# A change to a kernel

A Trainium2 kernel in raw Bass. Each change is traced through the code before it is run; then its result is given, and at the end why.

## The inputs

From the reference program:

~~~python
kernel_name = 'mk_metaformer_d1_conv_nhwc768_r4_6bacf0'
_drawn_inputs = setup_inputs
def setup_inputs(seed: int=0):
    np.random.seed(seed)
    _w = jnp.asarray
    def _rec_inputs():
        import jax
        import jax.numpy as jnp
        _gk = jax.random.key(seed)
        x = -0.0005963 + 1.001 * jax.random.normal(jax.random.fold_in(_gk, 1), (4, 32, 32, 192), jnp.float32)
        return x
    x = _rec_inputs()
    def _L0_conv_setup():
        import jax, jax.numpy as jnp
        import numpy as np
        B, H, W, DIM, HEADS = (4, 32, 32, 192, 12)
        HD = DIM // HEADS
        key = jax.random.key(seed)
        ks = jax.random.split(key, 5)
        return {'x': jax.random.normal(ks[0], (B, H, W, DIM), jnp.float32), 'qkv_w': jax.random.normal(ks[1], (3 * DIM, DIM), jnp.float32) * 0.02, 'qkv_b': jnp.zeros((3 * DIM,), jnp.float32), 'proj_w': jax.random.normal(ks[2], (DIM, DIM), jnp.float32) * 0.02, 'proj_b': jnp.zeros((DIM,), jnp.float32), 'rel_pos_h': jax.random.normal(ks[3], (2 * H - 1, HD), jnp.float32) * 0.02, 'rel_pos_w': jax.random.normal(ks[4], (2 * W - 1, HD), jnp.float32) * 0.02}
    _L0_conv_all = _L0_conv_setup()
    _L0_conv_in = {k: v for k, v in _L0_conv_all.items() if k in ('qkv_w', 'qkv_b', 'proj_w', 'proj_b', 'rel_pos_h', 'rel_pos_w')}
    del _L0_conv_all
    def _L0_ffn_setup():
        import jax, jax.numpy as jnp
        import numpy as np
        NUM_EXPERT = 8
        TOP_K = 1
        key = jax.random.key(seed)
        ks = jax.random.split(key, 6)
        B, S, D, E, F = (8, 512, 192, 8, 469)
        scale = 0.02
        return {'x': jax.random.normal(ks[0], (B, S, D), dtype=jnp.float32), 'Wg': jax.random.normal(ks[1], (E, D), dtype=jnp.float32) * scale, 'bg': jnp.zeros((E,), dtype=jnp.float32), 'W1': jax.random.normal(ks[2], (E, F, D), dtype=jnp.float32) * scale, 'W2': jax.random.normal(ks[3], (E, F, D), dtype=jnp.float32) * scale, 'W3': jax.random.normal(ks[4], (E, D, F), dtype=jnp.float32) * scale}
    _L0_ffn_all = _L0_ffn_setup()
    _L0_ffn_in = {k: v for k, v in _L0_ffn_all.items() if k in ('Wg', 'bg', 'W1', 'W2', 'W3')}
    del _L0_ffn_all
    return {'x': x, 'L0_conv_qkv_w': _L0_conv_in['qkv_w'], 'L0_conv_qkv_b': _L0_conv_in['qkv_b'], 'L0_conv_proj_w': _L0_conv_in['proj_w'], 'L0_conv_proj_b': _L0_conv_in['proj_b'], 'L0_conv_rel_pos_h': _L0_conv_in['rel_pos_h'], 'L0_conv_rel_pos_w': _L0_conv_in['rel_pos_w'], 'L0_ffn_Wg': _L0_ffn_in['Wg'], 'L0_ffn_bg': _L0_ffn_in['bg'], 'L0_ffn_W1': _L0_ffn_in['W1'], 'L0_ffn_W2': _L0_ffn_in['W2'], 'L0_ffn_W3': _L0_ffn_in['W3']}
def setup_inputs(seed=0):
    import zlib
    import numpy as np
    out = dict(_drawn_inputs(seed))
    spreads = {'L0_conv_qkv_b': (0.0, 0.326), 'L0_conv_proj_b': (0.0, 0.1), 'L0_ffn_bg': (0.0, 0.79)}
    factors = {'L0_conv_qkv_w': 8.0,
     'L0_conv_rel_pos_h': 8.0,
     'L0_conv_rel_pos_w': 8.0,
     'L0_ffn_Wg': 3.602,
     'L0_ffn_W1': 3.376,
     'L0_ffn_W2': 3.343,
     'L0_ffn_W3': 3.348}
    for name, (base, spread) in spreads.items():
        noise = np.random.default_rng([zlib.crc32(name.encode()), seed]).standard_normal(out[name].shape)
        drawn = base * np.exp(spread * noise) if base else spread * noise
        out[name] = jnp.asarray(drawn.astype(out[name].dtype))
    for name, factor in factors.items():
        out[name] = (out[name] * factor).astype(out[name].dtype)
    return out
~~~

## The kernel

This version passes the check below. Parts that the changes do not touch are left out, as marked.

~~~python
from contextlib import ExitStack
import concourse.bass as bass
from concourse import mybir
F32 = mybir.dt.float32
F16 = mybir.dt.float16
I32 = mybir.dt.int32
U32 = mybir.dt.uint32
ALU = mybir.AluOpType
ACT = mybir.ActivationFunctionType
AX = mybir.AxisListType.X
P = 128
B, H, W, D = 4, 32, 32, 192
HEADS, HD = 12, 16
N = H * W
T = B * N
TT = T // P
C = D // 2
BH = B * HEADS
HALF = 512
STEPS = T // HALF
TPS = HALF // P
HS = H // 2
KT = N // P
VW = HD + 1
SCALE = HD ** -0.5
EPS_ATT, EPS_FFN = 1e-6, 1e-5
class Shared:
    pass
class Step:
    def __init__(self, n, group, slot, total, known):
        self.n, self.group, self.slot, self.total, self.known = n, group, slot, total, known
    def before(self, k):
        return not self.known or self.n >= k
    def after(self, k):
        return not self.known or self.n + k < self.total
def steps(engine, total, unroll, body):
    groups = total // unroll
    for j in range(unroll):
        body(Step(j, 0, j, total, True))
    if groups > 2:
        with engine.Fori(1, groups - 1) as g:
            for j in range(unroll):
                body(Step(unroll * g + j, g, j, total, False))
    for n in range(max(unroll, unroll * (groups - 1)), total):
        body(Step(n, n // unroll, n % unroll, total, True))
# ... lines 46 to 49 left out
def project(nc, g):
    R = 2 * H - 1
    GROUPS = 3
    GH = HEADS // GROUPS
    X_CHUNKS = ((0, 4), (4, 8), (8, 16), (16, 32))
    ROOTS = ((0, 4), (4, 16), (16, 32))
# ... lines 56 to 58 left out
    with ExitStack() as ctx:
        sb = lambda name, shape, dt=F32: ctx.enter_context(nc.sbuf_tensor(name, shape, dt))
        sem = lambda name: ctx.enter_context(nc.semaphore(name))
        w = [sb("qkv_w_top", [P, 3 * D]), sb("qkv_w_tail", [P, 3 * D])]
        w_hi = [sb("w_hi_top", [P, 3 * D], F16), sb("w_hi_tail", [P, 3 * D], F16)]
        w_lo = [sb("w_lo_top", [P, 3 * D], F16), sb("w_lo_tail", [P, 3 * D], F16)]
        bias, bias16 = sb("qkv_bias", [1, 3 * D]), sb("qkv_bias_parts", [P, 3 * D], F16)
        ones = sb("ones_rows", [P, HALF], F16)
        stats = sb("stats", [P, TT, 6])
        mean, shift = sb("mean", [P, TT]), sb("shift", [P, TT])
        var, rstd, tmp = sb("var", [P, TT]), sb("rstd", [P, TT]), sb("tmp", [P, TT])
# ... lines 70 to 82 stand in the diff
        w_loaded, bias_loaded, ident_loaded, table_loaded = sem("w_loaded"), sem("bias_loaded"), sem("ident_loaded"), sem("table_loaded")
        stats_done, chain, root, root_done = sem("stats_done"), sem("att_chain"), sem("att_root"), sem("att_root_done")
        warm_set, shift_done, w_hi_done, w_split = sem("warm_set"), sem("shift_done"), sem("w_hi_done"), sem("w_split")
        bias_cleared, bias_hi_done, bias_split, v_sb_ones = sem("bias_cleared"), sem("bias_hi_done"), sem("bias_split"), sem("v_sb_ones")
        ones_set = sem("ones_set")
# ... lines 88 to 95 left out
        def parts(m):
# ... lines 97 to 125 left out
        def _(sp):
# ... lines 127 to 172 left out
            def normalize(n):
                pool.wait_ge(shift_done, 2 if n < 4 else 3)
                if n >= 2:
                    pool.wait_ge(xt_ps_ready, 2 * n - 2)
                for i in range(TPS):
                    t = n * TPS + i
                    nc.gpsimd.tensor_scalar(xn[:, n % 2, i, :], g.x_sb[:, t, :], rstd[:, t:t + 1], shift[:, t:t + 1],
                                            ALU.mult, ALU.add).then_inc(xn_next, 1)
# ... lines 181 to 274 left out
            def take_root(call):
                at, to = ROOTS[call]
                act.wait_ge(root, 2 * call + 1)
                nc.scalar.activation(rstd[:, at:to], var[:, at:to], ACT.Sqrt).then_inc(root_done, 1)
# ... lines 279 to 334 left out
            def transposes(n):
                j = n % 2
                if n == 0:
                    pe.wait_ge(xn_first, TPS)
                else:
                    pe.wait_ge(xn_next, TPS * n)
                    pe.wait_ge(xt_lo_ready, 2 * n)
                for i in range(TPS):
                    last = nc.tensor.transpose(ps[:, T_PS, i * P:(i + 1) * P], xn[:, j, i, 0:P], g.ident[:])
                last.then_inc(xt_ps_ready, 1)
                for i in range(TPS):
                    last = nc.tensor.transpose(ps[0:64, T_PS + 1, i * P:(i + 1) * P], xn[:, j, i, P:D], g.ident[:])
                last.then_inc(xt_ps_ready, 1)
# ... lines 348 to 404 left out
    q_hi, q_lo, k_hi, k_lo = (g.qk_split[i, part, bass.ds(slot * D + head * HD, HD), :] for i in range(2) for part in range(2))
    for at, src in ((0, k_hi), (K_LO, k_lo), (LOWER, k_hi)):
# ... lines 407 to 409 left out
        for at, src in ((0, (q_hi, q_lo)[i]), (LOWER, (q_lo, q_hi)[i])):
# ... lines 411 to 415 left out
        for part in range(2):
# ... lines 417 to 425 left out
def attention(nc, g):
    SLOTS = B
# ... lines 428 to 432 left out
    BANKS = 3
    MAX_AT, TURNED_AT, TURN = 8, 13, 2 * KT + 2
    HIGH = HD + 2 * HS
    with ExitStack() as ctx:
        sb = lambda name, shape, dt=F32: ctx.enter_context(nc.sbuf_tensor(name, shape, dt))
        sem = lambda name: ctx.enter_context(nc.semaphore(name))
        q_side, k_side, loaded, consts_loaded = g.q_side, g.k_side, g.loaded, g.att_consts_loaded
# ... lines 440 to 447 left out
        max_ps = [ctx.enter_context(nc.psum_tensor(f"max_ps{i}", [P, N], F32)) for i in range(2)]
        ring_ps = [ctx.enter_context(nc.psum_tensor(f"ring_ps{i}", [P, HALF], F32)) for i in range(BANKS)]
        out_ps = ctx.enter_context(nc.psum_tensor("out_ps", [P, QN], F32))
# ... lines 451 to 466 left out
        def slot(s, ahead=0):
            return (s.slot + ahead) % SLOTS
        def head(s, ahead=0):
            return s.group + (s.slot + ahead) // SLOTS
# ... lines 471 to 491 left out
        def _(pool):
# ... lines 493 to 518 left out
            def split_top(c):
                whole = g.weights[:, (c + 1) * FP:(c + 1) * FP + F]
                split_step(nc.gpsimd.tensor_copy(g.w_top[:, c, 0, 0:F], whole))
                split_step(nc.gpsimd.tensor_tensor(g.w_top[:, c, 1, 0:F], whole, g.w_top[:, c, 0, 0:F], ALU.subtract))
            by_channel = [w.rearrange("e k f -> k e f") for w in (g.w1_t, g.w2_t)]
            TAILS_FROM, TOPS_FROM = 4, 24
            for part in range(2):
                for j in range(2):
                    pool.wait_ge(g.rel_stored[part][j], 16 * (HEADS // 4))
            def load_tail(c):
                for half in range(2):
                    pool.dma_start(g.weights[half * TAIL:(half + 1) * TAIL, c * FP:c * FP + F],
# ... lines 531 to 538 stand in the diff
                    split_tail(c)
                if TOPS_FROM + LEAD <= n < TOPS_FROM + LEAD + 2 * EXPERTS:
                    c = n - TOPS_FROM - LEAD
                    pool.wait_ge(top_loaded[c % LEAD], 16 * (c // LEAD + 1))
                    split_top(c)
                if TAILS_FROM <= n < TAILS_FROM + 2 * EXPERTS:
                    load_tail(n - TAILS_FROM)
                if TOPS_FROM <= n < TOPS_FROM + 2 * EXPERTS:
# ... lines 547 to 550 left out
        def _(pe):
            pe.wait_ge(consts_loaded, 16 * 2 * SLOTS)
            pe.wait_ge(ident_cast, 1)
            def raw_scores(n, j, t, reused):
                if reused:
                    pe.wait_ge(tile_max, KT * n + t - 1)
                for quarter in (0, 2, 1, 3):
                    at = quarter // 2 * LOWER
                    keys = slice(quarter * QN, (quarter + 1) * QN)
                    last = nc.tensor.matmul(max_ps[t % 2][:, keys], q_side[j][at:at + HIGH, quarter, t * P:(t + 1) * P],
                                            k_side[j][at:at + HIGH, keys], start=True, stop=True, skip_group_check=True, tile_position=(at, 0))
                last.then_inc(raw_ready, 1)
            def bank_free(s, at):
                at, back = at - BANKS, 0
                while True:
                    if at < 0:
                        at, back = at + TURN, 1
# ... lines 568 to 587 left out
            def weighted_values(n, j, u):
                pe.wait_ge(exp_done, 2 * KT * n + GROUP * u + GROUP)
                for i in range(2):
                    tile = 2 * u + i
                    for quarter in range(QUARTERS):
                        queries = slice(quarter % 2 * QN, (quarter % 2 + 1) * QN)
                        last = nc.tensor.matmul(out_ps[quarter * 2 * HD:(quarter + 1) * 2 * HD, :], values[j][:, tile, :],
# ... lines 595 to 643 left out
        def _(act):
# ... lines 645 to 656 left out
            def step(s):
                for u in range(PAIR_TILES):
                    for i in range(GROUP):
# ... lines 660 to 662 left out
                        act.wait_ge(scores_ready, 2 * KT * s.n + k + 1)
                        nc.scalar.activation(probs[:, u % 2 * GROUP + i, :], ring_ps[turn_of(k) % BANKS][:], ACT.Exp).then_inc(exp_done, 1)
                        if u == 0 and i == 3 and s.before(1):
                            copy_out(s.n - 1, s.before(2))
                        if k + 1 == MAX_AT and s.after(1):
                            copy_max(s.n + 1, slot(s, 1), head(s, -1) + 1 if s.before(1) else None)
            steps(act, BH, SLOTS, step)
            copy_out(BH - 1, True)
        @block.vector
        def _(dve):
            def take_max(n, j, t, reused):
                dve.wait_ge(raw_ready, KT * n + t + 1)
# ... lines 675 to 688 stand in the diff
                for t in range(tiles):
                    take_max(n, n, t, False)
            def step(s):
                for u in range(PAIR_TILES):
                    for i in range(2):
                        if u == 0 and s.after(1):
                            take_max(s.n + 1, slot(s, 1), 6 + i, False)
# ... lines 696 to 704 stand in the diff
CHUNKS = [(c * FC, min(FC, F - c * FC)) for c in range(-(-F // FC))]
FFN_TILES = T // FT + EXPERTS - 1
SLOTS_ALL = FFN_TILES * FT
SG = SLOTS_ALL // P
TAIL = D - P
FP = 472
ROW_PART = 2 * P
AT_X = ROW_PART
ROW = AT_X + D
# ... lines 714 to 894 stand in the diff
    tt, stt = nc.vector.tensor_tensor, nc.vector.scalar_tensor_tensor
    tt(tmp, stats[:, :, 1], stats[:, :, 4], ALU.subtract).then_inc(chain, 1)
    tt(mean, stats[:, :, 1], stats[:, :, 4], ALU.add).then_inc(chain, 1)
    stt(var, stats[:, :, 2], eps * D, stats[:, :, 5], ALU.add, ALU.add).then_inc(chain, 1)
    dve.wait_ge(chain, LINKS * calls + 3)
    stt(tmp, tmp, 0.25, tmp, ALU.mult, ALU.mult).then_inc(chain, 1)
    dve.wait_ge(chain, LINKS * calls + 4)
    stt(var, var, 1.0 / D, tmp, ALU.mult, ALU.add).then_inc(root, 1)
    dve.wait_ge(root, 2 * calls + 1)
    dve.wait_ge(root_done, calls + 1)
    nc.vector.reciprocal(rstd, rstd).then_inc(chain, 1)
    dve.wait_ge(chain, LINKS * calls + 5)
    tt(tmp, rstd, rstd, ALU.mult).then_inc(chain, 1)
    dve.wait_ge(chain, LINKS * calls + 6)
    stt(tmp, tmp, -0.5, var, ALU.mult, ALU.mult).then_inc(chain, 1)
    dve.wait_ge(chain, LINKS * calls + 7)
    stt(rstd, tmp, 1.5, rstd, ALU.add, ALU.mult).then_inc(root, 1)
    dve.wait_ge(root, 2 * calls + 2)
    stt(shift, mean, -0.5, rstd, ALU.mult, ALU.mult).then_inc(shift_done, 1)
ROUTE_TABLES = {"tri": [P, P], "ones": [P, P], "expert": [P, EXPERTS, TT], "run": [P, EXPERTS, TT], "fills": [P, EXPERTS, T // FT],
                "tile_no": [P, FFN_TILES, EXPERTS], "group_no": [P, TT, SG], "lane_no": [P, P], "tile": [P, TT], "lane_of": [P, 1]}
def route(nc, g):
    E = EXPERTS
    FULL = T // FT
    LT = 8
    with ExitStack() as ctx:
        sb = lambda name, shape, dt=F32: ctx.enter_context(nc.sbuf_tensor(name, shape, dt))
        sem = lambda name: ctx.enter_context(nc.semaphore(name))
        tri, ones, expert, run, fills, tile_no, group_no, lane_no, tile, lane_of = (g.route_tables[name] for name in ROUTE_TABLES)
        best, which, hot, cand = sb("best", [P, TT]), sb("which", [P, TT]), sb("hot", [P, E, TT], F16), sb("cand", [P, TT, E])
        total, upto, place = sb("total", [P, E, TT]), sb("upto", [P, E, TT]), sb("place", [P, E, TT])
        over, tiles, ends, before = sb("over", [P, E, FULL]), sb("tiles", [P, E]), sb("ends", [P, E]), sb("before_", [P, E])
        passed, experts_f, slot_f, slot = sb("passed", [P, FFN_TILES, E]), sb("experts_f", [P, FFN_TILES]), sb("slot_f", [P, TT]), sb("slot", [P, TT], I32)
        group_i, group, lane = sb("group_i", [P, TT], I32), sb("group", [P, TT]), sb("lane", [P, TT])
# ... lines 929 to 932 left out
        found_ps = ctx.enter_context(nc.psum_tensor("found_ps", [P, HALF], F32))
        chain, hot_ready, counted = sem("route_chain"), sem("hot_ready"), sem("counted")
# ... lines 935 to 937 left out
        def _(pe):
# ... lines 939 to 943 left out
            for t in range(TT):
                if t % LT == 0:
                    pe.wait_ge(placed, t // LT + 1)
                last = nc.tensor.matmul(found_ps[:, 0:2 * SG], in_lane[:, t, :], by_group[:, t, :, :], start=(t == 0), stop=(t == TT - 1))
# ... lines 948 to 1003 left out
def experts(nc, g):
    with ExitStack() as ctx:
        sb = lambda name, shape, dt=F32: ctx.enter_context(nc.sbuf_tensor(name, shape, dt))
        sem = lambda name: ctx.enter_context(nc.semaphore(name))
        NC = len(CHUNKS)
        w_top, w_tail = sb("w_top", [P, S, 2, 2, FP], F16), sb("w_tail", [P, S, 2, FP], F16)
        w3 = sb("w3", [FC, S, NC, D])
        rows = g.slot_rows
        parts_of = lambda j: rows[:, j, 0:AT_X].bitcast(F16)
        tt = sb("slot_t", [P, S, 4, FT], F16)
# ... lines 1014 to 1016 left out
        psum = lambda name, shape, dt=F32: ctx.enter_context(nc.psum_tensor(name, shape, dt))
        t_ps = psum("slot_ps", [P, 2 * HALF], F16)
# ... lines 1019 to 1030 left out
        def _(pool):
# ... lines 1032 to 1051 left out
        def _(pe):
            def transposes(n, group, j, reused):
                pe.wait_ge(rows_loaded[j], 16 * (group + 1))
                if reused:
                    pe.wait_ge(t_copied, n)
                for c in range(4):
                    last = nc.tensor.transpose(t_ps[:, c * FT:(c + 1) * FT], parts_of(j)[:, c * P:(c + 1) * P], g.ident16[:])
                last.then_inc(t_ready, 1)
            def hidden(j, h):
                hi_top, hi_tail, lo_top, lo_tail = (tt[:, j, c, :] for c in range(4))
                for k in range(NC):
# ... lines 1063 to 1068 left out
                    last = nc.tensor.matmul(out, w_tail[:, j, h, some], lo_tail, start=False, stop=True, skip_group_check=True)
                last.then_inc(h_ready, 1)
            def output(n, j, reused):
                pe.wait_ge(hid_done, n + 1)
                pe.wait_ge(w3_taken, 2 * n + 2)
                if reused:
                    pe.wait_ge(y_added, n)
                for k, (at, size) in enumerate(CHUNKS):
                    last = nc.tensor.matmul(y_ps[:, 0:D], hid[0:size, j, k, :], w3[0:size, j, k, :], start=(k == 0), stop=(k == NC - 1))
                last.then_inc(y_ready, 1)
            transposes(0, 0, 0, False)
            def step(s):
                j = s.slot % S
                pe.wait_ge(top_taken, s.n + 1)
                pe.wait_ge(tail_taken, s.n + 1)
                pe.wait_ge(t_copied, s.n + 1)
# ... lines 1085 to 1095 stand in the diff
        def _(act):
            def copy_t(n, j, reused):
                act.wait_ge(t_ready, n + 1)
                if reused:
                    act.wait_ge(h_ready, 2 * (n - S + 1))
                nc.scalar.activation(tt[:, j].rearrange("p c t -> p (c t)"), t_ps[:, 0:4 * FT], ACT.Copy).then_inc(t_copied, 1)
            copy_t(0, 0, False)
            def step(s):
                act.wait_ge(h_ready, 2 * s.n + 1)
                if s.before(S):
                    act.wait_ge(hid_done, s.n - S + 1)
# ... lines 1107 to 1112 left out
        def _(dve):
            def add_residual(n, j, stores):
                dve.wait_ge(y_ready, n + 1)
                if stores is not None:
                    dve.wait_ge(y_stored[j], 16 * stores)
                nc.vector.tensor_tensor(y[:, j], y_ps[:, 0:D], rows[:, j, AT_X:ROW], ALU.add).then_inc(y_added, 1)
            tops = g.w_top.rearrange("p (e h) q f -> p e (h q f)", h=2)
            tails = g.w_tail.rearrange("p (e h) f -> p e (h f)", h=2)
            def take_hidden(e, j):
                nc.vector.tensor_copy(w_top[:, j:j + 1].rearrange("p s h q f -> p s (h q f)"), tops[:, bass.ds(e, 1), :]).then_inc(top_taken, 1)
                nc.vector.tensor_copy(w_tail[:, j:j + 1].rearrange("p s h f -> p s (h f)"), tails[:, bass.ds(e, 1), :]).then_inc(tail_taken, 1)
            def take_output(e, j):
                left = F - (NC - 1) * FC
                nc.vector.tensor_copy(w3[:, j:j + 1, 0:NC - 1, :], g.w3[:, bass.ds(e, 1), 0:NC - 1, :]).then_inc(w3_taken, 1)
                nc.vector.tensor_copy(w3[0:left, j:j + 1, NC - 1, :], g.w3[0:left, bass.ds(e, 1), NC - 1, :]).then_inc(w3_taken, 1)
            expert_of = lambda n: dve.value_load(g.tile_expert[0:1, bass.ds(n, 1)], min_val=0, max_val=EXPERTS - 1)
            for n in range(3):
                e = expert_of(n)
                if n < 2:
                    take_hidden(e, n)
# ... lines 1133 to 1145 stand in the diff
                    dve.wait_ge(y_ready, s.n - S + 1)
                nc.vector.tensor_tensor(hid[:, j].rearrange("p k t -> p (k t)"), h_ps[j][1][:],
# ... lines 1148 to 1153 stand in the diff
    import numpy as np
    r = np.arange(HS)
    tile, row, col = np.meshgrid(np.arange(KT), np.arange(P // HS), np.arange(HS), indexing="ij")
    row = (tile % 2 * (P // HS) + row).reshape(1, N)
    col = col.reshape(1, N)
    hot = np.concatenate([row == r[:, None], col == r[:, None]])
    return np.concatenate([hot, hot, np.ones((1, N), bool)]).astype(np.float16)
def constants():
    import numpy as np
    f = np.float32
    E = EXPERTS
# ... lines 1165 to 1180 left out
def build(nc, ins, out):
    g = Shared()
    g.ident_dram, g.head_mask_dram, g.key_rows_dram = ins["ident"], ins["head_mask"], ins["key_rows"]
    g.route_dram = {name: ins[name] for name in ROUTE_TABLES}
    g.x_tiles = ins["x"].rearrange("(t p) d -> p t d", p=P)
    g.qkv_wt, g.qkv_b, g.rel_tables = ins["qkv_wt"], ins["qkv_b"], [ins["rel_h"], ins["rel_w"]]
    g.proj_wt, g.proj_b, g.gate_wt, g.gate_b = ins["proj_wt"], ins["proj_b"], ins["gate_wt"], ins["gate_b"]
    g.w1_t, g.w2_t, g.w3_t = ins["w1_t"], ins["w2_t"], ins["w3_t"]
    g.out_rows = out
    g.qk_split = nc.dram_tensor("qk_split", [2, 2, B * D, N], F16, kind="Internal").ap()
    g.rel_split = nc.dram_tensor("rel_split", [2, 2, H, HEADS, B, N], F16, kind="Internal").ap()
    g.token_rows = nc.dram_tensor("token_rows", [T, ROW], F32, kind="Internal").ap()
    g.token_tiles = g.token_rows.rearrange("(t p) d -> p t d", p=P)
    with ExitStack() as ctx:
# ... lines 1195 to 1205 stand in the diff
        g.w_tail = g.weights[:, TOPS:].bitcast(F16).rearrange("p (c f) -> p c f", f=FP)
        with ExitStack() as attention_ctx:
            sb = lambda name, shape, dt=F32: attention_ctx.enter_context(nc.sbuf_tensor(name, shape, dt))
            g.v_sb = sb("v_sb", [P, BH, KT, VW])
            g.q_side = [sb(f"q_side{j}", [ROWS, 4, N], F16) for j in range(B)]
            g.k_side = [sb(f"k_side{j}", [ROWS, N], F16) for j in range(B)]
            g.loaded = [attention_ctx.enter_context(nc.semaphore(f"loaded{j}")) for j in range(B)]
            g.att_consts_loaded = attention_ctx.enter_context(nc.semaphore("att_consts_loaded"))
            g.rel_stored = [[attention_ctx.enter_context(nc.semaphore(f"rel_{part}_stored{j}")) for j in range(2)] for part in ("hi", "lo")]
            project(nc, g)
# ... lines 1216 to 1222 stand in the diff
        experts(nc, g)
def kernel(x, L0_conv_qkv_w, L0_conv_qkv_b, L0_conv_proj_w, L0_conv_proj_b, L0_conv_rel_pos_h, L0_conv_rel_pos_w,
           L0_ffn_Wg, L0_ffn_bg, L0_ffn_W1, L0_ffn_W2, L0_ffn_W3):
    import numpy as np
    import concourse.bacc as bacc
# ... lines 1228 to 1246 left out
~~~

## The check

Each version is built for the chip and then run in the instruction-level simulator with its race detector on. The run must end, and the outputs must be finite and agree with the reference within bounds. A version can fail by a data race, a semaphore race, a deadlock, NaN or inf, wrong values, a read of memory that it has not written, or a refusal by the build. The simulator fills memory that was never written with NaN and refuses most reads of bytes that still belong to an earlier tile.

## Change 1, to the kernel above

~~~diff
--- before.py
+++ after.py
@@ -70,13 +70,14 @@
         warm = sb("warm", [P, 1])
         xn = sb("xn", [P, 2, TPS, D])
         xt = [sb("xt_hi_top", [P, 2, HALF], F16), sb("xt_lo_top", [P, 2, HALF], F16), sb("xt_tail", [P, 2, HALF], F16)]
-        k_hi, k_lo = sb("k_hi", [P, 2, 2, HALF], F16), sb("k_lo", [P, 2, 2, HALF], F16)
         table, table_hi, table_lo = sb("table", [P, 2 * R]), sb("table_hi", [P, 2 * R], F16), sb("table_lo", [P, 2 * R])
         head_mask = sb("head_mask", [P, GH])
         t_hi, t_lo = sb("table_blocks_hi", [P, 2, R, GH], F16), sb("table_blocks_lo", [P, 2, R, GH], F16)
         rel_tiles = g.weights[:, 0:2 * B * N].bitcast(F16).rearrange("p (t b n) -> p t b n", t=4, b=B)
+        k_tiles = g.weights[:, 2 * B * N:2 * B * N + 4 * HALF].bitcast(F16)
+        k_hi, k_lo = (k_tiles[:, 4 * HALF * part:4 * HALF * (part + 1)].rearrange("p (s m n) -> p s m n", s=2, m=2) for part in range(2))
         rel = [[rel_tiles[:, 2 * part + j] for j in range(2)] for part in range(2)]
-        stack = g.att_sb[:].rearrange("p n t d -> p (n t d)").bitcast(F16).rearrange("p (g n) -> p g n", g=GROUPS)
+        stack = g.att_sb[:].rearrange("p t d -> p (t d)").bitcast(F16).rearrange("p (g n) -> p g n", g=GROUPS)
         ps = ctx.enter_context(nc.psum_tensor("project_ps", [P, 8, HALF], F32))
         T_PS, QK_PS, V_PS = 0, 2, 5
         x_loaded = [sem(f"x_loaded{c}") for c in range(len(X_CHUNKS))]
@@ -531,8 +532,14 @@
                                    by_channel[c % 2][P:D, c // 2]).then_inc(tail_loaded[c % LEAD], 16)
             def load_top(c):
                 pool.dma_start(g.weights[:, (c + 1) * FP:(c + 1) * FP + F], by_channel[c % 2][0:P, c // 2]).then_inc(top_loaded[c % LEAD], 16)
+            consts = [(g.route_tables[name][:], g.route_dram[name]) for name in ROUTE_TABLES]
+            for w, src, bias in ((g.proj_w, g.proj_wt, g.proj_b), (g.gate_w, g.gate_wt, g.gate_b)):
+                consts += [(w[0][:], src[0:C, :]), (w[1][0:C, :], src[C:D, :]), (w[1][C:C + 1, :], bias)]
+            CONSTS_FROM = BH - 2 - len(consts) // 2
             for n in range(BH):
                 step(Step(n, n // SLOTS, n % SLOTS, BH, True))
+                for dst, src in consts[2 * max(n - CONSTS_FROM, 0):2 * max(n + 1 - CONSTS_FROM, 0)]:
+                    pool.dma_start(dst, src).then_inc(g.gate_loaded, 16)
                 if TAILS_FROM + LEAD <= n < TAILS_FROM + LEAD + 2 * EXPERTS:
                     c = n - TAILS_FROM - LEAD
                     pool.wait_ge(tail_loaded[c % LEAD], 32 * (c // LEAD + 1))
@@ -675,14 +682,14 @@
                 if reused:
                     dve.wait_ge(max_repeated, n - 1)
                 nc.vector.tensor_reduce(neg_max[:, j % 2, t:t + 1], max_ps[t % 2][:], AX, ALU.max, negate=True).then_inc(tile_max, 1)
-            def normalize(n, at, reused):
+            def normalize(n, at, j, reused):
                 dve.wait_ge(turned, n + 1)
                 by_tile = turned_ps.rearrange("p (b q c) -> p q b c", b=2, q=QUARTERS)
                 if reused:
                     dve.wait_ge(att_done, n)
                 nc.vector.reciprocal(recip[:].rearrange("p (q b) -> p q b", b=2), by_tile[:, :, :, HD]).then_inc(recip_done, 1)
                 dve.wait_ge(recip_done, n + 1)
-                dst = g.att_sb[:, at].rearrange("p (q b) d -> p q b d", b=2)
+                dst = g.att_sb[:, j * KT:(j + 1) * KT, bass.ds(HD * at, HD)].rearrange("p (q b) d -> p q b d", b=2)
                 by = recip[:].rearrange("p (q b o) -> p q b o", b=2, o=1).broadcast_to([P, QUARTERS, 2, HD])
                 nc.vector.tensor_tensor(dst, by_tile[:, :, :, 0:HD], by, ALU.mult).then_inc(att_done, 1)
             for n, tiles in ((0, KT), (1, 6)):
@@ -696,9 +703,9 @@
                         if u >= 1 and s.after(2):
                             take_max(s.n + 2, slot(s, 2), 2 * (u - 1) + i, u == 1 and i == 0)
                     if u == 2 and s.before(1):
-                        normalize(s.n - 1, head(s, -1) + slot(s, -1) * HEADS, s.before(2))
+                        normalize(s.n - 1, head(s, -1), slot(s, -1), s.before(2))
             steps(dve, BH, SLOTS, step)
-            normalize(BH - 1, HEADS - 1 + (B - 1) * HEADS, True)
+            normalize(BH - 1, HEADS - 1, B - 1, True)
 FT = 128
 EXPERTS, F = 8, 469
 FC = 118
@@ -714,181 +721,220 @@
 S = 3
 R = 2 * S
 def gate(nc, g):
+    LAG = 3
+    ROOTS = ((0, 2), (2, 4), (4, 6), (6, 7), (7, 8))
+    BANKS, SLOTS = 3, 3
+    CONSTS = 16 * (6 + len(ROUTE_TABLES))
+    ended = {last - 1: r for r, (_, last) in enumerate(ROOTS)}
+    root_of = lambda s: next(r for r, (first, last) in enumerate(ROOTS) if first <= s < last)
     with ExitStack() as ctx:
         sb = lambda name, shape, dt=F32: ctx.enter_context(nc.sbuf_tensor(name, shape, dt))
         sem = lambda name: ctx.enter_context(nc.semaphore(name))
-        w = [sb("proj_w_top", [C, D]), sb("proj_w_bottom", [C + 1, D])]
-        wg = [sb("gate_w_top", [C, EXPERTS]), sb("gate_w_bottom", [C + 1, EXPERTS])]
-        att = sb("att", [P, 2, TPS, D])
+        w, wg = g.proj_w, g.gate_w
         at = [sb("at_top", [C, 2, HALF]), sb("at_bottom", [C + 1, 2, HALF])]
+        tt = [sb("tt_top", [C, 2, HALF]), sb("tt_bottom", [C + 1, 2, HALF])]
         stats = sb("stats2", [P, TT, 6])
         mean, shift = sb("mean2", [P, TT]), sb("shift2", [P, TT])
         var, rstd, tmp = sb("var2", [P, TT]), sb("rstd2", [P, TT]), sb("tmp2", [P, TT])
-        tn = sb("tn", [P, 2, TPS, D])
-        parts = sb("tn_parts", [P, 2, TPS, 2, ROW_PART], F16)
+        tn = sb("tn", [P, SLOTS, TPS, D])
+        parts = sb("tn_parts", [P, SLOTS, TPS, 2, ROW_PART], F16)
+        warm = sb("warm2", [P, 1])
         psum = lambda name, shape: ctx.enter_context(nc.psum_tensor(name, shape, F32))
-        t_ps = [psum(f"at_ps{c}", [C, HALF]) for c in range(2)]
-        p_ps = [psum(f"proj_ps{i}", [P, HALF]) for i in range(4)]
-        g_ps = [psum(f"gate_ps{i}", [P, TPS * EXPERTS]) for i in range(2)]
-        tables_loaded, experts_loaded = sem("tables_loaded"), sem("experts_loaded")
-        loaded, ones_set, att_ready = sem("gate_loaded"), sem("gate_ones"), sem("att_ready")
+        at_ps = [psum(f"at_ps{c}", [C, HALF]) for c in range(2)]
+        tt_ps = [psum(f"tt_ps{c}", [C, HALF]) for c in range(2)]
+        p_ps = [psum(f"proj_ps{i}", [P, HALF]) for i in range(BANKS)]
+        g_ps = psum("gate_ps", [P, TT * EXPERTS])
+        experts_loaded, ones_set, rows_zeroed, warmed = sem("experts_loaded"), sem("gate_ones"), sem("rows_zeroed"), sem("warmed")
         at_ps_ready, at_ready, proj_ready, x1_ready = sem("at_ps_ready"), sem("at_ready"), sem("proj_ready"), sem("x1_ready")
         stats_done, chain = sem("stats2_done"), sem("ffn_chain")
         root, root_done, shift_done, tn_ready = sem("root"), sem("root_done"), sem("shift2_done"), sem("tn_ready")
-        x1_stored, tn_stored = [[sem(f"{what}_stored{j}") for j in range(2)] for what in ("x1", "tn")]
-        tn_hi_done, tn_lo_done, tails_doubled, rows_zeroed = sem("tn_hi_done"), sem("tn_lo_done"), sem("tails_doubled"), sem("rows_zeroed")
+        last_ready = sem("last_tn_ready")
+        tn_hi_done, tn_lo_done, tails_doubled = sem("tn_hi_done"), sem("tn_lo_done"), sem("tails_doubled")
+        x1_stored, tn_stored = sem("x1_stored"), [sem(f"tn_stored{j}") for j in range(SLOTS)]
         tt_ps_ready, tt_ready, gate_ready, gate_copied = sem("tt_ps_ready"), sem("tt_ready"), sem("gate_ready"), sem("gate_copied")
         block = ctx.enter_context(nc.Block())
+        def wait_normalized(engine, s):
+            if s < STEPS - 1:
+                engine.wait_ge(tn_ready, s + 1)
+            else:
+                engine.wait_ge(last_ready, TPS)
         @block.sync
         def _(sp):
-            sp.dma_start(w[0][:], g.proj_wt[0:C, :]).then_inc(loaded, 16)
-            sp.dma_start(w[1][0:C, :], g.proj_wt[C:D, :]).then_inc(loaded, 16)
-            sp.dma_start(w[1][C:C + 1, :], g.proj_b).then_inc(loaded, 16)
-            sp.dma_start(wg[0][:], g.gate_wt[0:C, :]).then_inc(loaded, 16)
-            sp.dma_start(wg[1][0:C, :], g.gate_wt[C:D, :]).then_inc(loaded, 16)
-            sp.dma_start(wg[1][C:C + 1, :], g.gate_b).then_inc(loaded, 16)
-            for name in ROUTE_TABLES:
-                sp.dma_start(g.route_tables[name][:], g.route_dram[name]).then_inc(tables_loaded, 16)
+            load_experts(sp, g, experts_loaded)
             def store_residual(s):
-                sp.wait_ge(x1_ready, 2 * s.n + 2)
-                tiles = bass.ds(TPS * s.n, TPS)
-                sp.dma_start(g.token_tiles[:, tiles, AT_X:ROW], g.x_sb[:, tiles, :]).then_inc(x1_stored[s.slot], 16)
-            steps(sp, STEPS, 2, store_residual)
+                sp.wait_ge(x1_ready, 2 * s + 2)
+                tiles = slice(TPS * s, TPS * (s + 1))
+                sp.dma_start(g.token_tiles[:, tiles, AT_X:ROW], g.x_sb[:, tiles, :]).then_inc(x1_stored, 16)
             def store_normalized(s):
-                sp.wait_ge(tails_doubled, s.n + 1)
-                sp.dma_start(g.token_tiles[:, bass.ds(TPS * s.n, TPS), 0:AT_X],
-                             parts[:, s.slot].rearrange("p t q d -> p t (q d)").bitcast(F32)).then_inc(tn_stored[s.slot], 16)
-            steps(sp, STEPS, 2, store_normalized)
-            for j in range(2):
-                sp.wait_ge(x1_stored[j], 16 * (STEPS // 2))
-                sp.wait_ge(tn_stored[j], 16 * (STEPS // 2))
-            sp.wait_ge(tables_loaded, 16 * len(ROUTE_TABLES))
+                sp.wait_ge(tails_doubled, s + 1)
+                sp.dma_start(g.token_tiles[:, TPS * s:TPS * (s + 1), 0:AT_X],
+                             parts[:, s % SLOTS].rearrange("p t q d -> p t (q d)").bitcast(F32)).then_inc(tn_stored[s % SLOTS], 16)
+            for b in range(STEPS + LAG + 1):
+                if b < STEPS:
+                    store_residual(b)
+                if b >= LAG + 1:
+                    store_normalized(b - LAG - 1)
+            sp.wait_ge(x1_stored, 16 * STEPS)
+            for j in range(SLOTS):
+                sp.wait_ge(tn_stored[j], 16 * len(range(j, STEPS, SLOTS)))
+            sp.wait_ge(experts_loaded, 16 * (EXPERTS + 1))
         @block.gpsimd
         def _(pool):
-            nc.gpsimd.memset(at[1][C:C + 1, :, :], 1.0).then_inc(ones_set, 1)
-            pool.wait_ge(ones_set, 1)
             nc.gpsimd.memset(g.slot_rows[:], 0.0).then_inc(rows_zeroed, 1)
             pool.wait_ge(rows_zeroed, 1)
-            pool.wait_ge(loaded, 96)
-            load_experts(pool, g, experts_loaded)
+            def normalize(s):
+                pool.wait_ge(shift_done, root_of(s) + 1)
+                if s >= SLOTS:
+                    pool.wait_ge(tt_ps_ready, 2 * (s - SLOTS) + 2)
+                    pool.wait_ge(tn_hi_done, s - SLOTS + 1)
+                    pool.wait_ge(tn_lo_done, s - SLOTS + 1)
+                for i in range(TPS):
+                    t = TPS * s + i
+                    last = nc.gpsimd.tensor_scalar(tn[:, s % SLOTS, i, :], g.x_sb[:, t, :], rstd[:, t:t + 1], shift[:, t:t + 1], ALU.mult, ALU.add)
+                last.then_inc(tn_ready, 1)
             def double_tails(s):
-                pool.wait_ge(tn_hi_done, s.n + 1)
-                pool.wait_ge(tn_lo_done, s.n + 1)
-                nc.gpsimd.tensor_copy(parts[:, s.slot, :, :, D:ROW_PART], parts[:, s.slot, :, :, P:D]).then_inc(tails_doubled, 1)
-            for n in range(STEPS):
-                double_tails(Step(n, n // 2, n % 2, STEPS, True))
-            pool.wait_ge(experts_loaded, 16 * (EXPERTS + 1))
+                pool.wait_ge(tn_lo_done, s + 1)
+                both = parts[:, s % SLOTS]
+                nc.gpsimd.tensor_copy(both[:, :, :, D:ROW_PART], both[:, :, :, P:D]).then_inc(tails_doubled, 1)
+            for b in range(2, STEPS + LAG + 1):
+                if b - 2 < STEPS - 1:
+                    normalize(b - 2)
+                if b >= LAG + 1:
+                    double_tails(b - LAG - 1)
         @block.tensor
         def _(pe):
-            pe.wait_ge(loaded, 96)
-            pe.wait_ge(ones_set, 1)
-            def transposes(src, slot, ready):
+            pe.wait_ge(g.gate_loaded, CONSTS)
+            def turn_attention(s):
+                if s:
+                    pe.wait_ge(at_ready, 2 * s)
                 for c in range(2):
                     for i in range(TPS):
-                        last = nc.tensor.transpose(t_ps[c][:, i * P:(i + 1) * P], src[:, slot, i, c * C:(c + 1) * C], g.ident[:])
-                    last.then_inc(ready, 1)
-            pe.wait_ge(att_ready, 1)
-            transposes(att, 0, at_ps_ready)
+                        last = nc.tensor.transpose(at_ps[c][:, i * P:(i + 1) * P], g.att_sb[:, TPS * s + i, c * C:(c + 1) * C], g.ident[:])
+                    last.then_inc(at_ps_ready, 1)
             def project_out(s):
-                pe.wait_ge(at_ready, 2 * s.n + 2)
-                if s.after(1):
-                    pe.wait_ge(att_ready, s.n + 2)
-                    transposes(att, 1 - s.slot, at_ps_ready)
-                if s.before(2):
-                    pe.wait_ge(x1_ready, 2 * s.n - 2)
+                pe.wait_ge(at_ready, 2 * s + 2)
                 for i in range(TPS):
+                    n = 2 * s + i // 2
+                    if i % 2 == 0 and n >= BANKS:
+                        pe.wait_ge(x1_ready, n - BANKS + 1)
                     for c in range(2):
-                        last = nc.tensor.matmul(p_ps[2 * s.slot + i // 2][:, i % 2 * D:(i % 2 + 1) * D],
-                                                at[c][:, s.slot, i * P:(i + 1) * P], w[c][:], start=(c == 0), stop=(c == 1))
+                        last = nc.tensor.matmul(p_ps[n % BANKS][:, i % 2 * D:(i % 2 + 1) * D],
+                                                at[c][:, s % 2, i * P:(i + 1) * P], w[c][:], start=(c == 0), stop=(c == 1))
                     if i % 2:
                         last.then_inc(proj_ready, 1)
-            steps(pe, STEPS, 2, project_out)
-            pe.wait_ge(tn_ready, TPS)
-            transposes(tn, 0, tt_ps_ready)
+            def turn_normalized(s):
+                wait_normalized(pe, s)
+                if s:
+                    pe.wait_ge(tt_ready, 2 * s)
+                for c in range(2):
+                    for i in range(TPS):
+                        last = nc.tensor.transpose(tt_ps[c][:, i * P:(i + 1) * P], tn[:, s % SLOTS, i, c * C:(c + 1) * C], g.ident[:])
+                    last.then_inc(tt_ps_ready, 1)
             def gates(s):
-                pe.wait_ge(tt_ready, 2 * s.n + 2)
-                if s.after(1):
-                    pe.wait_ge(tn_ready, TPS * s.n + 2 * TPS)
-                    transposes(tn, 1 - s.slot, tt_ps_ready)
-                if s.before(2):
-                    pe.wait_ge(gate_copied, s.n - 1)
+                pe.wait_ge(tt_ready, 2 * s + 2)
                 for i in range(TPS):
+                    t = TPS * s + i
                     for c in range(2):
-                        last = nc.tensor.matmul(g_ps[s.slot][:, i * EXPERTS:(i + 1) * EXPERTS], at[c][:, s.slot, i * P:(i + 1) * P],
+                        last = nc.tensor.matmul(g_ps[:, t * EXPERTS:(t + 1) * EXPERTS], tt[c][:, s % 2, i * P:(i + 1) * P],
                                                 wg[c][:], start=(c == 0), stop=(c == 1))
                 last.then_inc(gate_ready, 1)
-            steps(pe, STEPS, 2, gates)
+            turn_attention(0)
+            pe.wait_ge(ones_set, 2)
+            for b in range(STEPS + LAG + 1):
+                if b + 1 < STEPS:
+                    turn_attention(b + 1)
+                if b < STEPS:
+                    project_out(b)
+                if LAG <= b < STEPS + LAG:
+                    turn_normalized(b - LAG)
+                if b >= LAG + 1:
+                    gates(b - LAG - 1)
         @block.scalar
         def _(act):
-            def gather_heads(n, head_group, slot, reused):
-                if reused:
-                    act.wait_ge(at_ps_ready, 2 * n - 2)
-                src = g.att_sb[:, bass.ds(head_group * HEADS, HEADS), slot * TPS:(slot + 1) * TPS, :]
-                nc.scalar.activation(att[:, slot].rearrange("p t (h d) -> p t h d", h=HEADS),
-                                     src.rearrange("p h t d -> p t h d"), ACT.Copy).then_inc(att_ready, 1)
-            gather_heads(0, 0, 0, False)
-            def copy_at(s):
-                if s.after(1):
-                    gather_heads(s.n + 1, s.group + s.slot, 1 - s.slot, s.before(1))
+            act.wait_ge(ones_set, 3)
+            nc.scalar.activation(warm[:], warm[:], ACT.Sqrt).then_inc(warmed, 1)
+            def copy_attention(s):
                 for c in range(2):
-                    act.wait_ge(at_ps_ready, 2 * s.n + c + 1)
-                    if s.before(2):
-                        act.wait_ge(proj_ready, 2 * s.n - 2)
-                    nc.scalar.activation(at[c][0:C, s.slot, :], t_ps[c][:], ACT.Copy).then_inc(at_ready, 1)
-            steps(act, STEPS, 2, copy_at)
-            act.wait_ge(root, 1)
-            nc.scalar.activation(rstd[:], var[:], ACT.Sqrt).then_inc(root_done, 1)
-            def copy_gates(n, slot):
-                act.wait_ge(gate_ready, n + 1)
-                nc.scalar.activation(g.gates[:, bass.ds(TPS * n, TPS), :], g_ps[slot][:], ACT.Copy).then_inc(gate_copied, 1)
-            def copy_tt(s):
-                act.wait_ge(tn_ready, TPS * s.n + TPS)
-                if s.before(2):
-                    act.wait_ge(tn_stored[s.slot], 16 * s.group)
-                nc.scalar.activation(parts[:, s.slot, :, 0, 0:D], tn[:, s.slot], ACT.Copy).then_inc(tn_hi_done, 1)
+                    act.wait_ge(at_ps_ready, 2 * s + c + 1)
+                    if s >= 2 and c == 0:
+                        act.wait_ge(proj_ready, 2 * s - 2)
+                    nc.scalar.activation(at[c][0:C, s % 2, :], at_ps[c][:], ACT.Copy).then_inc(at_ready, 1)
+            def take_root(r):
+                first, last = ROOTS[r]
+                act.wait_ge(root, 2 * r + 1)
+                tiles = slice(TPS * first, TPS * last)
+                nc.scalar.activation(rstd[:, tiles], var[:, tiles], ACT.Sqrt).then_inc(root_done, 1)
+            def copy_normalized(s):
                 for c in range(2):
-                    act.wait_ge(tt_ps_ready, 2 * s.n + c + 1)
-                    if s.before(2):
-                        act.wait_ge(gate_ready, s.n - 1)
-                    else:
-                        act.wait_ge(proj_ready, 2 * STEPS)
-                    nc.scalar.activation(at[c][0:C, s.slot, :], t_ps[c][:], ACT.Copy).then_inc(tt_ready, 1)
-                if s.before(1):
-                    copy_gates(s.n - 1, 1 - s.slot)
-            steps(act, STEPS, 2, copy_tt)
-            copy_gates(STEPS - 1, 1)
+                    act.wait_ge(tt_ps_ready, 2 * s + c + 1)
+                    if s >= 2 and c == 0:
+                        act.wait_ge(gate_ready, s - 1)
+                    nc.scalar.activation(tt[c][0:C, s % 2, :], tt_ps[c][:], ACT.Copy).then_inc(tt_ready, 1)
+            def split_high(s):
+                wait_normalized(act, s)
+                if s >= SLOTS:
+                    act.wait_ge(tn_stored[s % SLOTS], 16 * (s // SLOTS))
+                nc.scalar.activation(parts[:, s % SLOTS, :, 0, 0:D], tn[:, s % SLOTS], ACT.Copy).then_inc(tn_hi_done, 1)
+            copy_attention(0)
+            for b in range(STEPS + LAG):
+                if b + 1 < STEPS:
+                    copy_attention(b + 1)
+                if b - 1 in ended:
+                    take_root(ended[b - 1])
+                if b >= LAG:
+                    copy_normalized(b - LAG)
+                    split_high(b - LAG)
+            act.wait_ge(gate_ready, STEPS)
+            nc.scalar.activation(g.gates[:], g_ps[:], ACT.Copy).then_inc(gate_copied, 1)
         @block.vector
         def _(dve):
+            for rows in (at, tt):
+                nc.vector.memset(rows[1][C:C + 1, :, :], 1.0).then_inc(ones_set, 1)
+            nc.vector.memset(warm[:], 1.0).then_inc(ones_set, 1)
             def residual(s):
                 for i in range(2):
-                    dve.wait_ge(proj_ready, 2 * s.n + i + 1)
-                    x = g.x_sb[:, bass.ds(TPS * s.n + 2 * i, 2), :]
-                    nc.vector.tensor_tensor(x, p_ps[2 * s.slot + i][:, 0:2 * D].rearrange("p (t d) -> p t d", t=2), x,
-                                            ALU.add).then_inc(x1_ready, 1)
+                    n = 2 * s + i
+                    dve.wait_ge(proj_ready, n + 1)
+                    x = g.x_sb[:, 2 * n:2 * n + 2, :]
+                    nc.vector.tensor_tensor(x, p_ps[n % BANKS][:, 0:2 * D].rearrange("p (t d) -> p t d", t=2), x, ALU.add).then_inc(x1_ready, 1)
                 for i in range(TPS):
-                    dve.wait_ge(x1_ready, 2 * s.n + i // 2 + 1)
-                    t = TPS * s.n + i
+                    t = TPS * s + i
+                    dve.wait_ge(x1_ready, t // 2 + 1)
                     nc.vector.bn_stats(stats[:, t, :], g.x_sb[:, t, :]).then_inc(stats_done, 1)
-            steps(dve, STEPS, 2, residual)
-            dve.wait_ge(stats_done, TT)
-            inverse_root(nc, dve, stats, mean, var, rstd, shift, tmp, EPS_FFN, chain, root, root_done, shift_done)
-            dve.wait_ge(shift_done, 1)
-            def normalize(s):
-                if s.before(2):
-                    dve.wait_ge(tt_ps_ready, 2 * s.n - 2)
-                    dve.wait_ge(tn_stored[s.slot], 16 * s.group)
-                for i in range(TPS):
-                    t = TPS * s.n + i
-                    nc.vector.tensor_scalar(tn[:, s.slot, i, :], g.x_sb[:, t, :], rstd[:, bass.ds(t, 1)], shift[:, bass.ds(t, 1)],
-                                            ALU.mult, ALU.add).then_inc(tn_ready, 1)
-                dve.wait_ge(tn_hi_done, s.n + 1)
-                nc.vector.tensor_tensor(parts[:, s.slot, :, 1, 0:D], tn[:, s.slot], parts[:, s.slot, :, 0, 0:D], ALU.subtract).then_inc(tn_lo_done, 1)
-            steps(dve, STEPS, 2, normalize)
-def load_experts(pool, g, loaded):
+            def split_low(s):
+                dve.wait_ge(tn_hi_done, s + 1)
+                both = parts[:, s % SLOTS]
+                nc.vector.tensor_tensor(both[:, :, 1, 0:D], tn[:, s % SLOTS], both[:, :, 0, 0:D], ALU.subtract).then_inc(tn_lo_done, 1)
+            def take_root(r):
+                first, last = ROOTS[r]
+                dve.wait_ge(stats_done, TPS * last)
+                inverse_root(nc, dve, stats, mean, var, rstd, shift, tmp, EPS_FFN, chain, root, root_done, shift_done,
+                             tiles=slice(TPS * first, TPS * last), calls=r)
+            for b in range(STEPS + LAG + 1):
+                if LAG + 1 <= b < STEPS:
+                    split_low(b - LAG - 1)
+                if b < STEPS:
+                    residual(b)
+                if b in ended:
+                    take_root(ended[b])
+                if b == STEPS - 1:
+                    split_low(b - LAG)
+                    s = STEPS - 1
+                    dve.wait_ge(shift_done, len(ROOTS))
+                    dve.wait_ge(tt_ps_ready, 2 * (s - SLOTS) + 2)
+                    dve.wait_ge(tn_hi_done, s - SLOTS + 1)
+                    dve.wait_ge(tn_lo_done, s - SLOTS + 1)
+                    for i in range(TPS):
+                        t = TPS * s + i
+                        nc.vector.tensor_scalar(tn[:, s % SLOTS, i, :], g.x_sb[:, t, :], rstd[:, t:t + 1], shift[:, t:t + 1],
+                                                ALU.mult, ALU.add).then_inc(last_ready, 1)
+                if b > STEPS:
+                    split_low(b - LAG - 1)
+def load_experts(sp, g, loaded):
     NC, full = len(CHUNKS), (len(CHUNKS) - 1) * FC
     for e in range(EXPERTS):
-        pool.dma_start(g.w3[:, e, 0:NC - 1, :], g.w3_t[e, 0:full, :].rearrange("(c k) d -> k c d", k=FC)).then_inc(loaded, 16)
-    pool.dma_start(g.w3[0:F - full, :, NC - 1, :], g.w3_t[:, full:F, :].rearrange("e k d -> k e d")).then_inc(loaded, 16)
+        sp.dma_start(g.w3[:, e, 0:NC - 1, :], g.w3_t[e, 0:full, :].rearrange("(c k) d -> k c d", k=FC)).then_inc(loaded, 16)
+    sp.dma_start(g.w3[0:F - full, :, NC - 1, :], g.w3_t[:, full:F, :].rearrange("e k d -> k e d")).then_inc(loaded, 16)
 def inverse_root(nc, dve, stats, mean, var, rstd, shift, tmp, eps, chain, root, root_done, shift_done, tiles=slice(0, TT), calls=0):
     LINKS = 7
     stats, mean, var, rstd, shift, tmp = stats[:, tiles, :], mean[:, tiles], var[:, tiles], rstd[:, tiles], shift[:, tiles], tmp[:, tiles]
@@ -1085,11 +1131,11 @@
                 if s.before(S):
                     pe.wait_ge(hid_done, s.n - S + 1)
                 hidden(j, 0)
-                if s.before(1):
-                    output(s.n - 1, (j - 1) % S, s.before(2))
                 if s.after(1):
                     transposes(s.n + 1, s.group + (s.slot + 1) // R, (s.slot + 1) % R, True)
                 hidden(j, 1)
+                if s.before(1):
+                    output(s.n - 1, (j - 1) % S, s.before(2))
             steps(pe, N_T, R, step)
             output(N_T - 1, (N_T - 1) % S, True)
         @block.scalar
@@ -1133,13 +1179,8 @@
                 take_output(e, n)
             def step(s):
                 j, two = s.slot % S, (s.slot + 2) % S
-                if s.before(1):
-                    back = (s.slot - 1) % R
-                    add_residual(s.n - 1, back, (s.group - (s.slot == 0)) if s.before(R + 1) else None)
                 if s.after(2):
                     e = expert_of(s.n + 2)
-                if s.after(2) and s.before(1):
-                    take_output(e, two)
                 dve.wait_ge(silu_done, s.n + 1)
                 dve.wait_ge(h_ready, 2 * s.n + 2)
                 if s.before(S):
@@ -1148,6 +1189,11 @@
                                         act_sb[:, j].rearrange("p k t -> p (k t)"), ALU.mult).then_inc(hid_done, 1)
                 if s.after(2):
                     take_hidden(e, two)
+                if s.before(1):
+                    back = (s.slot - 1) % R
+                    add_residual(s.n - 1, back, (s.group - (s.slot == 0)) if s.before(R + 1) else None)
+                if s.after(2) and s.before(1):
+                    take_output(e, two)
             steps(dve, N_T, R, step)
             add_residual(N_T - 1, (N_T - 1) % R, (N_T - 1) // R)
 def key_rows():
@@ -1195,11 +1241,15 @@
         sb = lambda name, shape, dt=F32: ctx.enter_context(nc.sbuf_tensor(name, shape, dt))
         g.ident = sb("ident_sb", [P, P])
         g.x_sb = sb("x_sb", [P, TT, D])
-        g.att_sb = sb("att_sb", [P, BH, KT, HD])
+        g.att_sb = sb("att_sb", [P, TT, D])
         g.gates = sb("gates_sb", [P, TT, EXPERTS])
         g.tile_expert = sb("tile_expert", [P, FFN_TILES], I32)
         g.slot_token = sb("slot_token", [P, FFN_TILES], U32)
         g.ident16 = sb("ident16", [P, P], F16)
+        g.route_tables = {name: sb(name + "_sb", shape, F16 if name in ("tri", "ones") else F32) for name, shape in ROUTE_TABLES.items()}
+        g.proj_w = [sb("proj_w_top", [C, D]), sb("proj_w_bottom", [C + 1, D])]
+        g.gate_w = [sb("gate_w_top", [C, EXPERTS]), sb("gate_w_bottom", [C + 1, EXPERTS])]
+        g.gate_loaded = ctx.enter_context(nc.semaphore("gate_loaded"))
         TOPS = (2 * EXPERTS + 1) * FP
         g.weights = sb("expert_weights", [P, TOPS + EXPERTS * FP])
         g.w_top = g.weights[:, 0:2 * EXPERTS * FP].bitcast(F16).rearrange("p (c q f) -> p c q f", q=2, f=FP)
@@ -1216,7 +1266,6 @@
             attention(nc, g)
         sb = lambda name, shape, dt=F32: ctx.enter_context(nc.sbuf_tensor(name, shape, dt))
         g.slot_rows = sb("slot_rows", [P, R, ROW])
-        g.route_tables = {name: sb(name + "_sb", shape, F16 if name in ("tri", "ones") else F32) for name, shape in ROUTE_TABLES.items()}
         g.w3 = sb("w3_all", [FC, EXPERTS, len(CHUNKS), D])
         gate(nc, g)
         route(nc, g)
~~~

### Trace

1. The hunks, in order.
 - project: `k_hi`, `k_lo` move from their own SBUF tensors into `g.weights` columns from 2*B*N; `stack` follows the new `att_sb` shape.
 - attention pool: 16 constant DMAs (10 tables and 6 weights) increment `g.gate_loaded`.
 - attention vector: `normalize` writes `g.att_sb[:, j*KT:(j+1)*KT, bass.ds(HD*at, HD)]`.
 - gate: rewritten, with LAG 3, ROOTS in five parts, three banks, three `tn` slots and one `g_ps`.
 - `load_experts` issues from sync. `inverse_root` is called from gate with `tiles` and `calls`.
 - experts: `output` moves after `hidden(j, 1)`; `add_residual` and `take_output` move after `take_hidden`.
 - build: `att_sb` is [P, TT, D]; route tables, `proj_w`, `gate_w` and `gate_loaded` are allocated early.

2. k tiles. `g.weights` has (17 + 8)*472 = 11800 fp32 columns. `rel_tiles` takes 2*4*1024 = 8192. `k_tiles` takes 8192 to 10240, which is 4096 fp16, and each part has 2048 = 2*2*512. That fits. Expert weights are loaded there by pool in attention after `pool.wait_ge(g.rel_stored[part][j], ...)`. The k stores to `qk_split` read `k_hi` and `k_lo`. Does something order the k stores before `load_tail`? `load_tail(c)` starts at n = 4 and writes `c*FP` columns of a staging row; attention step 0 needs `loaded` DMAs that read `qk_split`. The projection's last lines are left out, but DRAM k must be stored before attention loads it, and pool tails begin only at pool step 4, whose loads follow. Columns 8192 to 10240 lie in `w_tail` (from 17*472 = 8024), written by `split_tail` at n >= 4+LEAD. Attention loads the k of every batch slot in its first heads, and a load of qk_split waits for the stores. Closed as far as the printed lines show.

3. att layout. `att_sb` per partition was 48*8*16 = 6144 floats; TT*D = 32*192 = 6144. `stack` bitcasts to 12288 fp16 = 3*4096. Same bytes. `dst` is [P, 8 tiles, 16] rearranged "p (q b) d" with b=2, q=4: legal. Token t = j*8 + tile matches batch j, and channel = head*16. `head(s,-1)` for s.slot 0 is group + (-1)//4 = group-1, slot 3: batch 3. Final call is at=11, j=3. In Fori, `HD * at` is an expression of g inside ds. Correct.

4. Constants. `len(consts)` = 10 + 6 = 16; CONSTS_FROM = 48-2-8 = 38. At n = 38 the slice is [0:2], at n = 37 it is [0:0], at n = 45 [14:16]. All 16 are issued. CONSTS = 16*(6+10) = 256, waited by pe. Pool is SWDGE: dtypes must match or cast, and both are allowed. `pool.dma_start(dst, src)` increments g.gate_loaded by 16 each, full sum 256, so only complete data passes. The `w` shapes [96,192], [97,192] fit the source. The loop variable `bias` shadows nothing that is read later. The route block reads tables on other engines after gate: does anything order them? pe waits 256 in gate, and the Block end joins the engines; formerly sync waited for the tables in the same manner.

5. Space. Moved-in growth during attention: tables are tri 256 B and ones 256 B, expert and run 1024 B each, fills 8*32*4 = 1024 B, tile_no 39*8*4 = 1248 B, group_no 32*39*4 = 4992 B, lane_no 512 B, tile 128 B, lane_of 4 B: about 10.5 KB, plus weights 1.6 KB. k tensors freed 8 KiB in project. Persistent total: ident 512, x 24576, att 24576, gates 1024, small 312, ident16 256, weights 47200, about 98.5 KB; tables 12 KB gives 110.5 KB. Attention context: v_sb 48*8*17*4 = 26112, q_side 4*8192 = 32768, k_side 8192: 67 KB, total 177.6 KB of about 208 KiB = 212992 B. Project's own: w 4608, hi/lo 4608, bias 2304+1152, ones 1024, stats 768, five small 640, xn 6144, xt 6144, table 504+252+504, mask 16, t blocks 2*2*63*4*2 = 2016: 30.7 KB, total 208.3 KB before omitted lines. Exact: persistent 512+24576+24576+1024+156+156+256+47200 = 98456; tables 10468, weights 768*2+32*2 = 1600; sum 110524. Plus 67072 = 177596. Project 4608+2304+2304+2304+1152+1024+768+640+4+6144+6144+1260+16+2016 = 30688, giving 208284 B, against about 212,800. Padding of under 32 B each adds at most a few hundred bytes. Fits by about 4 KB; the printed hunk accounts for lines 70 to 82, and the listing of sb names ends there.

6. Gate PSUM: at_ps 2, tt_ps 2, p_ps 3, g_ps [P, 256] 1: eight banks. `g_ps` gets start=True groups on disjoint columns, each group closed by its c=1 matmul before the next starts, so clearing bits costs nothing. ACT reads it only after gate_ready 8. Gate SBUF: slot_rows 6*(448*4) = 10752, w3 8*4*192*4 = 24576, at/tt 4*4096 = 16384, tn 9216, parts 3*4*2*256*2 = 12288: small enough.

7. Ones and at. `ones_set` has three increments, all DVE: pe waits 2, act waits 3. Memset starts at partition 96 for one row, a quadrant start. pe's first matmul uses at, increments 1 and 2 come in order on a FIFO engine. tt's row is the second. Covered by 2.

8. PE loop. turn_attention(b+1) waits at_ready 2(b+1), met by copies of b. at slot reuse: copy_attention(s) waits proj_ready 2s-2, meaning steps to s-2 complete. project_out n=3 waits x1_ready 1. b=0: n=0,1. Good. turn_normalized(0) at b=3 needs tn_ready 1: pool normalize(0) waits shift_done 1, from root 0 over s 0..1, ended[1]=0, at DVE b=1. ACT takes root when b-1=1, b=2, after copy_attention(3). copy_attention(3) needs pe turn_attention(3) at pe b=2 and proj_ready 4, pe b=1. pe b=1 needs x1_ready 1 (n=3). pe b=2 comes after project_out(1), which needs x1_ready 1; turn_attention(3) precedes project_out(2). DVE's take_root(0) waits root_done 1 after residual(1). No cycle.

9. Later roots. ROOTS end at s=1,3,5,6,7. ACT: take_root(1) at b=4, after copy_attention(5) and before copy_normalized(1). copy_attention(5) needs pe b=4 turn_attention(5), after pe b=3 which includes project_out(3) and turn_normalized(0). project_out(3), n=6,7 waits x1_ready 4, 5, residual(2) on DVE after take_root(0). Fine. DVE b=3 take_root(1) waits root_done 2; ACT b=3 has copy_attention(4), copy_normalized(0), split_high(0), needing only tn 0. copy_attention(5) waits proj_ready 8 = step 3. Fine. DVE b=4: split_low(0) waits tn_hi_done 1. b=5 take_root(2): ACT b=6 take, after b=4 and b=5 copies of 1 and 2: turn_normalized(2) at pe b=5 needs tn_ready 3: normalize(2) waits root 1, done. pool normalize(3) at b=5 waits tt_ps_ready 2, tn_hi_done 1, tn_lo_done 1: split_low(0) at DVE b=4. pe b=5's project_out(5) n=10 waits x1_ready 8, i.e. residual(3); n=11 waits 9, i.e. residual(4) at DVE b=4. Fine.

10. Tail. DVE b=6: split_low(2)? b-LAG-1 = 2 in range 4<=b<8; b=4..7 do 0..3. b=7: split_low(3), residual(7), take_root(4), then split_low(4), then tn normalize for 7. split_low(3) waits tn_hi_done 4: ACT b=6. take_root(3) at b=6 waits ACT b=7's take, after ACT b=6: copy_normalized(3) needs pe b=6 turn_normalized(3): tn_ready 4, roots[1], and project_out(6): n=12 waits x1_ready 10, residual(4); n=13 waits 11, residual(5). OK; gates(2) fine. take_root(4) at ACT b=8, after b=7 copy_normalized(4): normalize(4) uses root 2; pool waits lo 2: done. pe b=7 project_out(7): n=15 waits x1_ready 13, residual(6). Good. split_high(4) slot 1 waits tn_stored[1] 16: store(1) needs tails_doubled 2, pool b=5 after normalize(3). sp: store_residual(5) precedes; residual(5) done by DVE b=5. For split_high(3), stored 0 after sp b=4. Fine. DVE normalizes 7 waits tt_ps_ready 10, hi 5, lo 5: split_low(4) just issued. Pool's normalize(6), b=8: tn_ready 7, waits lo 4. b>8: split_low(5),(6),(7) at b = 9,10,11; range(STEPS+LAG+1)=range(12). b=8 does none: correct, since split_low(4) is done.

11. Pool races: double_tails waits only lo; lo waited hi, so hi is transitive. double(s) vs split_high(s+3) reuse: through tn_stored. double's pool write vs split_low(s+3): DVE waits tn_hi_done, ACT waited tn_stored. Chained. tn slot 1 rewritten by DVE for s=7: split/turn of 4 done. Pool normalizes read x_sb while DVE residual writes other tiles. Sync reads x only. ACT's rstd slice write against pool's reads of other tiles: disjoint. `stats_done` TPS*last: 8, 16, 24, 28, 32 one per tile. chain LINKS*calls + 3: seven per call, three tt plus stt(tmp), reciprocal, tmp, tmp = 7. root two per call. shift_done one per call. The last take_root waits nothing of shift; next call's tmp is a different tile slice. rstd of root 4 waits shift_done 5.

12. tt_ps reuse: turn_normalized waits tt_ready 2s. tt slot: copy_normalized(s) waits gate_ready s-1, i.e. gates(s-2). pe b: gates(b-4) after turn_normalized(b-3). copy(s=2) needs gates(0), pe b=4; fine. Sem wait races: tn_ready only pool; last_ready only DVE. gate end waits: x1_stored 128, tn_stored 3,3,2; good. x1_stored waits only at the total. tn_stored on `tn_stored[s%3]` has in-flight single DMA per slot. gate_loaded in-flight all to total.

13. SBUF reuse: w3 and slot_rows land on attention's freed memory; sync starts load_experts first in gate, after attention's Block end. Attention's pool DMAs into weights are persistent and consumed by splits. Closed.

14. Experts. pe: output(n-1) after hidden(n,1). PE waits in output: hid_done n, w3_taken 2n, y_added n-1. DVE step n: hid mul waits h_ready 2n+2, which PE hidden(n,1) gives before output(n-1). Then add_residual(n-1) waits y_ready n: given by PE after hid_done n (DVE step n-1) . take_output(n+2) into slot (n+2)%3 = (n-1)%3 comes after add_residual(n-1) that waited y_ready n. Good. take_hidden(n+2) writes w_top slot (n-1)%3: h_ready 2n+2. `e` still holds. PE `s.before(S): hid_done n-2`. w3_taken for output(n-1) 2n: preloaded 3 at start covers; later take_output(m) at step m-2. DVE hid slot wait `dve.wait_ge(y_ready, s.n - S + 1)` = n-2: add_residual(n-2) at step n-1 waited n-1. rows reuse by the pool: gathers of rows into back slot presumably wait y_added or y_stored; transposes n+1 wait rows_loaded, whose lead with R=6 exceeds 2. PE transposes(n+1) waits t_copied n+1, already met. h_ps reuse: ACT reads h_ps of n in its Silu, and PE's hid_done wait covers it. No cycle: DVE step n needs PE hidden(n,1), PE output(n-1) needs DVE step n-1's hid and step n-2's add. Final output(N_T-1) with y_added N_T-1: in the last DVE step add_residual(N_T-2). Good.

15. Forecast: nothing found. The riskiest new access is the `k_hi`/`k_lo` overlay on `g.weights`, later overwritten from attention's pool; `pool.wait_ge(g.rel_stored...)` covers rel tiles, and k bytes rest on the waits for the k stores in projection lines left out. The space in project is the second risk, at about 4 KB spare. A pass is the likelier result.

Verdict before the run: it passes the check (chance of passing: 72 in 100).

### Result

The version passed the check. It also gave the right result on a Trainium2 chip.

## Why change 1 passed

A near version deadlocked:

~~~text
DeadlockException: Deadlock detected!
simulate(): machine quiescent with 17 timeline(s) still parked — deadlock:
  core 0 I-5419: parked on SemWait { wait: SyncWait { sync_type: semaphore, id: 191, ant_name: Some("tails_doubled"), wait_mode: sem_ge_imm, wait_value: Some(5), wait_reg: None }, receive_overhead_ns: 0 }
  core 0 I-5491: parked on SemWait { wait: SyncWait { sync_type: semaphore, id: 190, ant_name: Some("tn_lo_done"), wait_mode: sem_ge_imm, wait_value: Some(5), wait_reg: None }, receive_overhead_ns: 35 }
[cut]
~~~

From that version to this one:

~~~diff
--- before.py
+++ after.py
@@ -919,4 +919,5 @@
                     take_root(ended[b])
                 if b == STEPS - 1:
+                    split_low(b - LAG)
                     s = STEPS - 1
                     dve.wait_ge(shift_done, len(ROOTS))
@@ -928,5 +929,5 @@
                         nc.vector.tensor_scalar(tn[:, s % SLOTS, i, :], g.x_sb[:, t, :], rstd[:, t:t + 1], shift[:, t:t + 1],
                                                 ALU.mult, ALU.add).then_inc(last_ready, 1)
-                if b >= STEPS:
+                if b > STEPS:
                     split_low(b - LAG - 1)
 def load_experts(sp, g, loaded):
~~~

The likeliest break is DVE's schedule around the last normalization. In the pass `b == STEPS - 1` (b = 7), DVE writes `tn` for s = 7 into slot 1. That slot held s = 4, so DVE first runs `dve.wait_ge(tn_lo_done, s - SLOTS + 1)`, a wait for 5.

DVE alone increments `tn_lo_done`, and the fifth increment is `split_low(4)`. The line `split_low(b - LAG)` places it before that wait. Its own need, `tn_hi_done` at 5, is met by ACT at b = 7, in the same pass as `copy_normalized(4)`. `if b > STEPS:` then gives `split_low` of 5, 6 and 7 at b = 9, 10 and 11, so 4 is not done twice.

The near version lacked the early call and ran `split_low(4)` at b = 8, after the wait. By b = 7 it had done only `split_low` of 0 to 3, so the semaphore stood at 4 and DVE blocked on its own later instruction.

The message shows a wait for `tn_lo_done` at 5, likely DVE's or pool's `double_tails(4)`, which wants the same value. The wait for `tails_doubled` at 5 is likely sync's `store_normalized(4)`. The deciding rule comes from the code: on one in-order queue, an increment must stand before the wait that needs it.

The trace in hindsight. The forecast was right. Step 10 decided it: "waits tt_ps_ready 10, hi 5, lo 5: split_low(4) just issued", with the b = 8 pass correctly found empty.

Step 14 is false in "PE output(n-1) needs DVE step n-1's hid and step n-2's add". The wait is `y_added` at n-1, whose last increment is `add_residual(n-2)`, and that stands in DVE step n-1. The order remains free of a cycle.

Step 9 is too narrow in "needing only tn 0": in the same ACT pass `copy_attention(4)` also waits for `at_ps_ready` at 9 and 10 and for `proj_ready` at 6. PE can give these without DVE's `take_root(1)`, so the conclusion stands. Step 11 misnames the links of `chain` in "three tt plus stt(tmp)": the first three are two `tt` and the `stt` that writes `var`. The count of seven is right.

Step 2 rested on left-out projection and attention lines for the k stores, step 5 on left-out allocations, and step 14 guessed in "presumably wait y_added or y_stored". The pass settles that the allocation fits and that the simulator met no race there.

To carry over. When a software-pipelined loop moves one stage's last step to another engine, check that each increment which its slot-reuse waits need and which that engine itself makes stands earlier on that engine's own queue, and that the loop's later bounds neither skip nor repeat it.
